# A change to a kernel

A Trainium2 kernel in raw Bass. Each change is traced through the code before it is run; then its result is given, and at the end why.

## The inputs

From the reference program:

~~~python
kernel_name = 'mk_adaln_d2_jaxref_r4_6d753e'
~~~

The reference program's inputs, by name, type and shape:

~~~text
L0_attn_X: float32 [2, 2048, 256]
L0_attn_W_q: float32 [256, 256]
L0_attn_W_k: float32 [256, 256]
L0_attn_W_v: float32 [256, 256]
L0_attn_W_o: float32 [256, 256]
L0_ffn_gate_w: float32 [8, 256]
L0_ffn_expert_w: float32 [8, 256, 256]
L0_c: float32 [2, 256]
L0_wmod: float32 [256, 1536]
L1_attn_key: float32 [512, 4, 256]
L1_attn_value: float32 [512, 4, 256]
L1_attn_u_w: float32 [512, 256]
L1_attn_u_b: float32 [512]
L1_attn_v_w: float32 [512, 256]
L1_attn_v_b: float32 [512]
L1_attn_o_w: float32 [256, 512]
L1_attn_o_b: float32 [256]
L1_attn_pos: float32 [8, 511]
L1_attn_zero: float32 [8, 1]
L1_attn_neg: float32 [8, 511]
L1_ffn_ln_w: float32 [256]
L1_ffn_Wg: float32 [256, 8]
L1_ffn_bg: float32 [8]
L1_ffn_W1a: float32 [8, 256, 1024]
L1_ffn_b1a: float32 [8, 1024]
L1_ffn_W1b: float32 [8, 256, 1024]
L1_ffn_b1b: float32 [8, 1024]
L1_ffn_W2: float32 [8, 1024, 256]
L1_ffn_b2: float32 [8, 256]
L1_c: float32 [2, 256]
L1_wmod: float32 [256, 1536]
~~~

## The kernel

This version passes the check below. Parts that the changes do not touch are left out, as marked.

~~~python
from contextlib import ExitStack
import numpy as np
import concourse.bass as bass
from concourse import mybir
F32 = mybir.dt.float32
BF16 = mybir.dt.bfloat16
I32 = mybir.dt.int32
U32 = mybir.dt.uint32
F32R = mybir.dt.float32r
ACT = mybir.ActivationFunctionType
ALU = mybir.AluOpType
AX = mybir.AxisListType
# ... lines 13 to 16 left out
CH = 512
TPC = CH // P
NCH = NTOK // CH
CPS = T // CH
NT = NTOK // P
H0, DH = 16, 16
HG = 4
NS = B * H0 // HG
JT = T // P
VW = 32
SPLIT = 3
Q_PARTS = (0, 0, 1, 1, 0, 2)
K_PARTS = (0, 1, 0, 1, 2, 0)
QROWS = DH * len(Q_PARTS)
# ... lines 31 to 55 left out
    def __init__(self, engine, sem, start=0):
        self.engine, self.sem, self.start, self.n = engine, sem, start, 0
# ... lines 58 to 65 left out
def first(i):
    return isinstance(i, int) and i == 0
def at(i, step, n):
    return slice(i * step, i * step + n) if isinstance(i, int) else bass.ds(i * step, n)
# ... lines 70 to 77 left out
    def sem(self, name):
        taken = self.nc.alloc_semaphore(name)
        Mem.of_stage.append(taken)
        return taken
# ... lines 82 to 166 left out
        for which in (GA, GB):
# ... lines 168 to 207 left out
def load_scores_rows(engine, k, s, qa, ka, loaded, groups=range(len(Q_PARTS))):
    for g in groups:
        qp, kp = Q_PARTS[g], K_PARTS[g]
        for dst, qk, part in ((qa, 0, qp), (ka, 1, kp)):
            src = k.qk_scr[qk, part][s * HG * DH:(s + 1) * HG * DH, :].rearrange("(h d) t -> d h t", h=HG)
# ... lines 213 to 215 left out
def projections(nc, a, k):
    with ExitStack() as stack:
# ... lines 218 to 225 left out
        parts = m.sb("parts", [P, 2, SPLIT, KT, CH], BF16)
# ... lines 227 to 232 left out
        h_ready, turned, hT_high, hT_ready = m.sem("a_h_ready"), m.sem("a_turned"), m.sem("a_hT_high"), m.sem("a_hT_ready")
# ... lines 234 to 239 left out
        NHG = H0 // HG
# ... lines 241 to 249 left out
        def last_chunk(i):
            return isinstance(i, int) and i == NCH - 1
        with nc.Block() as block:
            @block.sync
            def _(sp):
                def store(i):
# ... lines 256 to 258 left out
                    for hg in range(NHG):
                        sp.dma_start(
                            k.v_scr[at(b * NHG + hg, 1, 1), :, at(c, TPC, TPC), :].rearrange("s p u n -> (s p) u n"),
                            va[:, :, HG * hg:HG * hg + HG, :].rearrange("p u h n -> p u (h n)")).then_inc(va_stored, 16)
                    for qk in range(2):
                        sp.wait_ge(last_part, 2 * i + qk + 1)
                        for part in range(SPLIT):
# ... lines 266 to 273 left out
                for qk in range(2):
                    sp.wait_ge(parts_stored[qk], 16 * SPLIT * NCH)
                sp.wait_ge(va_stored, 16 * NHG * NCH)
            @block.gpsimd
            def _(pool):
                def add(i, qk):
                    pool.wait_ge(qk_taken, 4 * i + 2 * qk + 2)
                    if not first(i):
# ... lines 282 to 294 left out
                nc.gpsimd.memset(k.ka0[QROWS:QROWS + SPLIT, :, :], 1.0).then_inc(ones0_set, 1)
# ... lines 296 to 302 left out
            def _(dve):
                def norm(i):
                    c = Count(dve, own, AGGREGATE_STEPS + NORM_STEPS * i)
                    if not first(i):
                        dve.wait_ge(turned, i)
# ... lines 308 to 324 left out
                def chunk(i, par):
                    if not last_chunk(i):
                        norm(i + 1)
                    if first(i):
# ... lines 329 to 345 left out
            def _(act):
                def round_hT(i, par):
                    act.wait_ge(turned, i + 1)
                    nc.scalar.activation(hT[:, par, HI, :, :], p_t[:, :, :], ACT.Copy).then_inc(hT_high, 1)
                def take_v(i):
                    act.wait_ge(v_psum, i + 1)
                    if first(i):
# ... lines 353 to 357 left out
                def split(i, qk):
                    act.wait_ge(rot_ready, 2 * i + qk + 1)
                    if not first(i):
                        act.wait_ge(parts_stored[qk], 16 * SPLIT * i)
# ... lines 362 to 364 left out
                def load_first_stage(third):
                    if third == 0:
                        for qk in range(2):
                            act.wait_ge(parts_stored[qk], 16 * SPLIT * CPS)
# ... lines 369 to 372 left out
                def chunk(i, par):
# ... lines 374 to 376 left out
                    split(i, 0)
                    split(i, 1)
                    if isinstance(i, int) and CPS <= i < CPS + 3:
                        load_first_stage(i - CPS)
                act.wait_ge(w_loaded, 16)
                for cols in columns:
                    nc.scalar.activation(w[:, HI, :, cols], raw[:, :, cols], ACT.Copy).then_inc(w_high, 1)
                round_hT(0, 0)
                for i in range(NCH):
                    chunk(i, i % 2)
            @block.tensor
            def _(pe):
                def turn(i):
                    pe.wait_ge(h_ready, i + 1)
                    if not first(i):
                        pe.wait_ge(hT_ready, i)
                    for kt in range(KT):
                        for u in range(TPC):
                            last = nc.tensor.transpose(p_t[:, kt, u * P:(u + 1) * P], h[:, u, kt * P:(kt + 1) * P],
                                                       k.ident[:, :])
                    last.then_inc(turned, 1)
                def product(i, par, qk):
                    for s in range(2):
                        if not (first(i) and qk == 0):
                            pe.wait_ge(qk_taken, 4 * i + 2 * qk + s - 1)
                        for mb in range(KT):
                            for kt in range(KT):
                                col = (2 * qk + s) * D + mb * P
                                for wp, hp in PRODUCTS:
                                    last = nc.tensor.matmul(p_qk[:, s, mb, :], w[:, wp, kt, col:col + P], hT[:, par, hp, kt, :],
                                                            start=(kt, wp, hp) == (0, HI, HI),
                                                            stop=(kt, wp, hp) == (KT - 1, LO, HI))
                        last.then_inc(qk_psum, 1)
                def chunk(i, par):
                    pe.wait_ge(hT_ready, i + 1)
                    if first(i):
                        pe.wait_ge(w_ready, 3)
                    product(i, par, 0)
                    if not first(i):
                        pe.wait_ge(va_ready, i)
                    for u in range(TPC):
                        for kt in range(KT):
                            for wp, hp in PRODUCTS:
                                last = nc.tensor.matmul(p_v[:, u, :], hT[:, par, hp, kt, u * P:(u + 1) * P],
                                                        w[:, wp, kt, 4 * D:5 * D],
                                                        start=(kt, wp, hp) == (0, HI, HI),
                                                        stop=(kt, wp, hp) == (KT - 1, LO, HI))
                    last.then_inc(v_psum, 1)
                    if not last_chunk(i):
                        turn(i + 1)
                    product(i, par, 1)
                turn(0)
                all_chunks(pe, chunk)
UNITS = sum(TPC * (c + 1) for c in range(CPS))
NBUF = 3
def attention(nc, a, k):
    with ExitStack() as stack:
        m = Mem(nc, stack)
        NPROBS, NSCORES = 3, 3
        qa_rest = m.sb("qa", [P, NBUF - 1, HG, T], BF16)
        ka_rest = m.sb("ka", [P, NBUF - 1, HG, T], BF16)
        va_rest = m.sb("va3", [P, NBUF - 1, JT, HG * VW])
        qa = [k.qa0] + [qa_rest[:, n, :, :] for n in range(NBUF - 1)]
        ka = [k.ka0] + [ka_rest[:, n, :, :] for n in range(NBUF - 1)]
        va = [k.va0] + [va_rest[:, n, :, :] for n in range(NBUF - 1)]
        probs = m.sb("probs", [P, NPROBS, HG, CH])
        tile_max = m.sb("tile_max", [P, HG, TPC, CPS])
        row_max = m.sb("row_max", [P, HG, TPC])
        max_rest = m.sb("max_rest", [P, HG, TPC])
        max_parts = m.sb("max_parts", [P, TPC, SPLIT, HG], BF16)
        max_rows = m.sb("max_rows", [SPLIT * HG, 2, CH], BF16)
        o_sb = m.sb("o_sb", [P, CH])
        recip = m.sb("recip", [P, TPC, HG])
        p_s = m.ps("p_s", [P, NSCORES, CH])
        p_m = m.ps("p_m", [P, 2, 2, CH])
        p_o = m.ps("p_o", [P, CH])
        stage_loaded = k.stage_loaded
        scores_ready, probs_ready, probs_used = m.sem("scores_ready"), m.sem("probs_ready"), m.sem("probs_used")
# ... lines 455 to 461 stand in the diff
        sign, mag = (qa[IDLE][:, n, 0:2 * B * D].bitcast(F32).rearrange("p (b d) -> p b d", b=B) for n in range(2))
        gates_own = m.sem("b_gates_own")
# ... lines 464 to 469 stand in the diff
        assert len(max_units) == NMAX == 2 * len(units)
        diag_no = {}
        for n, (c, j) in enumerate(units):
            if j >= TPC * c:
                diag_no[n] = len(diag_no)
        DIAGS = len(diag_no)
        MAX_LEAD = 22
        MAXIMA = [(2, 1), (1, 0), (1, 0), (1, 0), (2, 1), (1, 2), (2, 1), (1, 0), (2, 0), (2, 0),
                  (2, 0), (1, 1), (1, 0), (2, 0), (2, 1), (1, 0), (2, 1), (1, 1), (1, 1), (2, 0),
                  (2, 1), (1, 0), (1, 0), (1, 1), (2, 1), (1, 1), (1, 1), (1, 0), (1, 0), (2, 1),
                  (1, 0), (2, 1), (1, 2), (2, 1), (1, 0), (2, 1), (1, 1), (1, 1), (1, 1), (1, 0)]
        assert sum(map(sum, MAXIMA)) == NMAX
        TURN_MAXIMA = {5: (2, False), 19: (3, False), 23: (0, True), 31: (1, True)}
        AFTER_O, AFTER_TURN_O = 0, 3
        assert UNITS - MAX_LEAD == 18 and AFTER_TURN_O == TPC - 1
        assert (NS - 2) % NBUF == 0
        def ends_chunk(u):
            c, i, bank, hp = max_units[u]
            return (i, bank, hp) == (TPC - 1, c, HG // 2 - 1)
        def all_stages(engine, stage):
            stage(0, 0, True, 1)
            with engine.Fori(0, (NS - 2) // NBUF) as turn:
                for n in range(1, NBUF + 1):
                    stage(NBUF * turn + n, n % NBUF, True, turn + (n + 1) // NBUF + ((n + 1) % NBUF > 0))
            stage(NS - 1, (NS - 1) % NBUF, False, 0)
        def maxima_of(n, pair, more):
            u0 = 2 * MAX_LEAD + sum(map(sum, MAXIMA[:n])) + (MAXIMA[n][0] if pair else 0)
            return [u for u in range(u0, u0 + MAXIMA[n][pair]) if u < NMAX or more]
        def maxima_turned_at(s, n, more):
            c, following = TURN_MAXIMA.get(n, (None, False))
            if c is None or following and not more:
                return None
            return (s + 1 if following else s), c
        def output_at(s, n):
            c, j = units[n]
            if j != AFTER_TURN_O or not c and first(s):
                return None
            return (s, c - 1) if c else (s - 1, CPS - 1)
        M_ORDER, S_ORDER = [], []
        for n, (c, j) in enumerate(units):
            M_ORDER += [("max", u) for pair in range(2) for u in maxima_of(n, pair, True)]
            S_ORDER += [("exp", HG * n + h) for h in range(HG)]
            if n in TURN_MAXIMA:
                S_ORDER.append(("rows", CPS * TURN_MAXIMA[n][1] + TURN_MAXIMA[n][0]))
            if j == AFTER_TURN_O:
                M_ORDER.append(("out", c - 1))
        M_AT, S_AT = {x: i for i, x in enumerate(M_ORDER)}, {x: i for i, x in enumerate(S_ORDER)}
        assert len(M_ORDER) % 2 == 0
        def m_bank(x):
            return M_AT[x] % 2
        def s_bank(x, buf):
            return (M_SHIFT * buf + S_AT[x]) % NSCORES
        M_SHIFT = len(S_ORDER) % NSCORES
        def wait_m_bank(pe, s, x, more):
            i = M_AT[x] - 2
            if i < 0:
                what, which = M_ORDER[i]
                which -= NMAX if what == "max" else CPS
                if first(s):
                    what, which = "max", 2 * MAX_LEAD + i
            else:
                what, which = M_ORDER[i]
            if first(s) and (what, which) == ("out", -1):
                what, which = M_ORDER[i - 2]
            if not more and what == "max" and which >= NMAX:
                while what == "max" and which >= NMAX:
                    i -= 2
                    what, which = M_ORDER[i]
            if what == "max":
                pe.wait_ge(max_taken, NMAX * s + which + 1)
            else:
                pe.wait_ge(att_ready, CPS * s + which + 2)
        def wait_s_bank(pe, s, x, more):
            i = S_AT[x] - NSCORES
            if i < 0 and first(s):
                if i + NSCORES < 2:
                    pe.wait_ge(max_rows_ready, i + NSCORES + 1)
                return
            if not more and S_ORDER[i][0] == "rows" and S_ORDER[i][1] >= CPS:
                i -= NSCORES
            what, which = S_ORDER[i]
            if what == "rows":
                pe.wait_ge(max_rows_ready, CPS * (s if i >= 0 else s - 1) + which + 1)
            else:
                pe.wait_ge(probs_ready, HG * UNITS * s + which + 1 - (0 if i >= 0 else HG * UNITS))
        with nc.Block(no_gpsimd_drain=True) as block:
            @block.gpsimd
            def _(pool):
                def load(s):
                    if s >= NBUF:
                        pool.wait_ge(probs_used, UNITS * (s - NBUF + 1))
                    load_scores_rows(pool, k, s, qa[s % NBUF], ka[s % NBUF], stage_loaded[s % NBUF])
                    load_values(pool, k, s, va[s % NBUF][:, :, :], stage_loaded[s % NBUF])
                def mask(s, n):
                    c, j = units[n]
                    lo = (j - TPC * c) * P
                    for h in range(HG):
                        pool.wait_ge(probs_ready, HG * (UNITS * s + n) + h + 1)
                        block_ = probs[:, (UNITS * s + n) % NPROBS, h, lo:lo + P]
                        last = nc.gpsimd.affine_select(block_, block_, pattern=[[1, P]], compare_op=ALU.is_ge, fill=0.0, base=0,
                                                       channel_multiplier=-1)
                    last.then_inc(diag_masked, 1)
                for s in range(1, NBUF):
                    load(s)
                for s in range(NS):
                    for n in diag_no:
                        mask(s, n)
                        if diag_no[n] == 2 * TPC - 1:
                            if s == 0:
                                pool.wait_ge(diag_masked, 2 * TPC)
                                for n1 in range(1, NBUF):
                                    nc.gpsimd.memset(ka[n1][QROWS:QROWS + SPLIT, :, :], 1.0).then_inc(ones_set, 1)
                                pool.wait_ge(ones_set, NBUF - 1)
                            elif s + NBUF - 1 < NS:
                                load(s + NBUF - 1)
            @block.sync
            def _(sp):
# ... lines 587 to 598 stand in the diff
                        if turned:
                            place(turned[0], (buf + TURN_MAXIMA[n][1]) % NBUF, turned[1])
                clear_last_stage(sp)
                for c in range(2):
                    place(0, 0, c)
                all_stages(sp, stage)
            @block.tensor
            def _(pe):
                def maximum(s, buf, u, at_bank):
                    c, i, bank, hp = max_units[u]
                    width = CH if bank < c else P * (i + 1)
                    for hh in range(2):
                        hd = 2 * hp + hh
                        q0 = (c * TPC + i) * P
                        last = nc.tensor.matmul(p_m[:, at_bank, hh, 0:width], qa[buf][0:QROWS, hd, q0:q0 + P],
                                                ka[buf][0:QROWS, hd, bank * CH:bank * CH + width],
                                                start=True, stop=bank < c)
                        if bank == c:
                            last = nc.tensor.matmul(p_m[:, at_bank, hh, width - P:width], k.identb[:, :],
                                                    k.masks[:, :], start=False, stop=True)
                    last.then_inc(max_scores, 1)
                def scores(s, buf, n, h, more):
                    c, j = units[n]
                    lo = max(0, j - TPC * c) * P
                    x = ("exp", HG * n + h)
                    wait_s_bank(pe, s, x, more)
                    nc.tensor.matmul(p_s[:, s_bank(x, buf), lo:CH], ka[buf][0:QROWS + SPLIT, h, j * P:(j + 1) * P],
                                     qa[buf][0:QROWS + SPLIT, h, c * CH + lo:(c + 1) * CH],
                                     start=True, stop=True).then_inc(scores_ready, 1)
                def values(s, buf, n):
                    c, j = units[n]
                    lo = max(0, j - TPC * c) * P
                    if n in diag_no:
                        pe.wait_ge(diag_masked, DIAGS * s + diag_no[n] + 1)
                    else:
                        pe.wait_ge(probs_ready, HG * (UNITS * s + n) + HG)
                    if j == 0 and (c or not first(s)):
                        pe.wait_ge(o_taken, CPS * s + c)
                    for h in range(HG):
                        last = nc.tensor.matmul(p_o[VW * h:VW * (h + 1), lo:CH], va[buf][:, j, VW * h:VW * (h + 1)],
                                                probs[:, (buf * UNITS + n) % NPROBS, h, lo:CH], start=j == 0, stop=j == TPC * (c + 1) - 1)
                    last.then_inc(probs_used, 1)
                def turn_maxima(n, at_bank):
                    pe.wait_ge(max_parts_ready, n + 1)
                    rows = p_s[:, at_bank, :].bitcast(BF16)
                    for i in range(TPC):
                        last = nc.tensor.transpose(rows[0:SPLIT * HG, i * P:(i + 1) * P],
                                                   max_parts[:, i, :, :].rearrange("p s h -> p (s h)"), k.identb[:, :])
                    last.then_inc(max_turned, 1)
                def turn_outputs(s, c, at_bank):
                    pe.wait_ge(o_taken, CPS * s + c + 1)
                    for u in range(TPC):
                        last = nc.tensor.transpose(p_m[:, at_bank, 0, u * P:(u + 1) * P], o_sb[:, u * P:(u + 1) * P],
                                                   k.ident[:, :])
                    last.then_inc(o_turned, 1)
                def stage(s, buf, more, loads):
# ... lines 655 to 661 stand in the diff
                            scores(s, buf, n, 2 * pair, more)
                            scores(s, buf, n, 2 * pair + 1, more)
                            if pair:
                                if n:
                                    values(s, buf, n - 1)
                                elif not first(s):
                                    values(s - 1, (buf - 1) % NBUF, UNITS - 1)
                            for u in maxima_of(n, pair, more):
                                if u == NMAX:
                                    pe.wait_ge(stage_loaded[nbuf], 16 * LOADS * loads)
                                wait_m_bank(pe, s, ("max", u), more)
                                if u < NMAX:
                                    maximum(s, buf, u, m_bank(("max", u)))
                                else:
                                    maximum(s + 1, nbuf, u - NMAX, m_bank(("max", u)))
                        turned = maxima_turned_at(s, n, more)
                        if turned:
                            x = ("rows", CPS * TURN_MAXIMA[n][1] + TURN_MAXIMA[n][0])
                            wait_s_bank(pe, s, x, more)
                            turn_maxima(CPS * turned[0] + turned[1], s_bank(x, buf))
                        out = output_at(s, n)
                        if out:
                            x = ("out", c - 1)
                            wait_m_bank(pe, s, x, more)
                            turn_outputs(*out, m_bank(x))
                pe.wait_ge(k.stage0_loaded, 16 * LOADS)
                for u in range(2 * MAX_LEAD):
                    if u >= 2:
                        pe.wait_ge(max_taken, u - 1)
                    maximum(0, 0, u, u % 2)
                    if ends_chunk(u):
                        turn_maxima(max_units[u][0], max_units[u][0])
                all_stages(pe, stage)
                values(NS - 1, (NS - 1) % NBUF, UNITS - 1)
                pe.wait_ge(att_ready, CPS * NS)
                pe.wait_ge(max_taken, NMAX * NS)
                turn_outputs(NS - 1, CPS - 1, 0)
            @block.scalar
            def _(act):
                def exponentials(s, buf, n):
                    c, j = units[n]
                    lo = max(0, j - TPC * c) * P
                    if n >= NPROBS or not first(s):
                        act.wait_ge(probs_used, UNITS * s + n - NPROBS + 1)
                    for h in range(HG):
                        act.wait_ge(scores_ready, HG * (UNITS * s + n) + h + 1)
                        nc.scalar.activation(probs[:, (buf * UNITS + n) % NPROBS, h, lo:CH],
                                             p_s[:, s_bank(("exp", HG * n + h), buf), lo:CH], ACT.Exp,
                                             scale=DH ** -0.5).then_inc(probs_ready, 1)
                def take_o(s, c, n_last):
                    act.wait_ge(probs_used, UNITS * s + n_last + 1)
                    nc.scalar.activation(o_sb[:, :], p_o[:, :], ACT.Copy).then_inc(o_taken, 1)
# ... lines 714 to 720 stand in the diff
                    for n, (c, j) in enumerate(units):
                        exponentials(s, buf, n)
                        if j == AFTER_O and c:
                            take_o(s, c - 1, n - 1)
                        elif j == AFTER_O and not first(s):
                            take_o(s - 1, CPS - 1, UNITS - 1)
                        turned = maxima_turned_at(s, n, more)
                        if turned:
                            at_bank = s_bank(("rows", CPS * TURN_MAXIMA[n][1] + TURN_MAXIMA[n][0]), buf)
                            take_rows(CPS * turned[0] + turned[1], turned[1], at_bank)
                for c in range(2):
                    take_rows(c, c, c)
                all_stages(act, stage)
                take_o(NS - 1, CPS - 1, UNITS - 1)
            @block.vector
            def _(dve):
                def take_max(s, u, at_bank):
                    c, i, bank, hp = max_units[u]
                    width = CH if bank < c else P * (i + 1)
                    dve.wait_ge(max_scores, NMAX * s + u + 1)
                    nc.vector.tensor_reduce(out=tile_max[:, 2 * hp:2 * hp + 2, i, bank], in_=p_m[:, at_bank, :, 0:width],
                                            op=ALU.max, axis=AX.X).then_inc(max_taken, 1)
                def split_max(s, c):
                    n = CPS * s + c
                    step = Count(dve, own, MAX_OWN * n)
                    dve.wait_ge(max_taken, NMAX * s + sum(ends_chunk(u) * (u + 1) for u in range(NMAX) if max_units[u][0] == c))
                    if not first(n):
                        dve.wait_ge(max_turned, n)
                    part = [max_parts[:, :, q, :].rearrange("p i h -> p h i") for q in range(SPLIT)]
                    step.step(nc.vector.tensor_reduce(out=row_max[:, :, :], in_=tile_max[:, :, :, 0:c + 1],
                                                      op=ALU.max, axis=AX.X))
                    step.step(nc.vector.tensor_scalar(part[0], row_max[:, :, :], -1.0, None, ALU.mult))
                    step.step(nc.vector.scalar_tensor_tensor(out=max_rest[:, :, :], in0=row_max[:, :, :], scalar=-1.0,
                                                             in1=part[0], op0=ALU.mult, op1=ALU.subtract))
                    step.step(nc.vector.tensor_copy(part[1], max_rest[:, :, :]))
                    nc.vector.tensor_tensor(part[2], max_rest[:, :, :], part[1], ALU.subtract).then_inc(max_parts_ready, 1)
                    assert step.n == MAX_OWN
                def divide(s, c, at_bank):
                    n = CPS * s + c
                    b = s // (H0 // HG)
                    dve.wait_ge(o_turned, n + 1)
                    o = p_m[:, at_bank, 0, :].rearrange("p (u h w) -> p u h w", u=TPC, h=HG)
                    nc.vector.reciprocal(recip[:, :, :], o[:, :, :, DH]).then_inc(recip_ready, 1)
                    dve.wait_ge(recip_ready, n + 1)
                    nc.vector.tensor_tensor(
                        k.x[:, at(b * JT + c * TPC, 1, TPC), at(s % (H0 // HG), HG * DH, HG * DH)]
                        .rearrange("p u (h d) -> p u h d", h=HG),
                        o[:, :, :, 0:DH], recip[:, :, :].unsqueeze(3).to_broadcast([P, TPC, HG, DH]),
                        ALU.mult).then_inc(att_ready, 1)
                def stage(s, buf, more, loads):
                    for n, (c, j) in enumerate(units):
                        for pair in range(2):
                            for u in maxima_of(n, pair, more):
                                of, v = (s, u) if u < NMAX else (s + 1, u - NMAX)
                                take_max(of, v, m_bank(("max", u)))
                                if ends_chunk(v):
                                    split_max(of, max_units[v][0])
                        out = output_at(s, n)
                        if out:
                            divide(*out, m_bank(("out", c - 1)))
                nc.vector.memset(recip[:, :, :], 0.0).then_inc(att_ready, 1)
                for u in range(2 * MAX_LEAD):
                    take_max(0, u, u % 2)
                    if ends_chunk(u):
                        split_max(0, max_units[u][0])
                all_stages(dve, stage)
                dve.wait_ge(probs_used, UNITS * (NS - 2) + 1)
                guard_gates(nc, k, Count(dve, gates_own), sign, mag)
                divide(NS - 1, CPS - 1, 0)
class ExpertWeights:
    def __init__(self, nc, m):
        self.raw, self.raw_gate = m.sb("c_raw", [P, KT, E0 * D]), m.sb("c_raw_gate", [P, KT, E0])
        self.w = m.sb("w_expert", [P, 2, KT, E0 * D], F32R)
        self.gate = m.sb("w_gate0", [P, 2, KT, E0], F32R)
        self.iota = m.sb("iota_e", [P, E0])
    def bank(self, x, bank):
        return x[:, :, bank * CH:(bank + 1) * CH]
BANKS = E0 * D // CH
def output_projection(nc, a, k, ew):
    with ExitStack() as stack:
        m = Mem(nc, stack)
        w = m.sb("wo", [P, KT, D])
        xin = m.sb("o_xin", [P, 2, TPC, D])
        still = m.sb("o_still", [P, 2, TPC, D])
        aT = m.sb("o_aT", [P, 2, KT, CH])
        gated = m.sb("o_gated", [P, TPC, D])
        p_t = m.ps("o_pt", [P, 2, KT, CH])
        p_o = m.ps("o_po", [P, 2, TPC, D])
        w_loaded, still_ready = m.sem("o_w_loaded"), m.sem("o_still_ready")
        x_loaded = [m.sem(f"o_x_loaded{n}") for n in range(2)]
        turned, aT_ready, product = m.sem("o_turned_"), m.sem("o_aT_ready"), m.sem("o_product")
        scaled, x1_ready = m.sem("o_scaled"), m.sem("o_x1_ready")
# ... lines 813 to 816 left out
        with nc.Block() as block:
# ... lines 818 to 844 left out
            def _(act):
                def keep(i):
                    if i >= 2:
                        act.wait_ge(turned, i - 1)
                    nc.scalar.activation(still[:, i % 2, :, :], k.x[:, rows_of(i), :], ACT.Copy).then_inc(still_ready, 1)
                def copy(i):
                    act.wait_ge(turned, i + 1)
# ... lines 852 to 868 left out
            def _(pe):
                def turn(i):
# ... lines 871 to 877 left out
                    last.then_inc(turned, 1)
# ... lines 879 to 902 left out
def top1_experts(nc, a, k, ew):
    EPB = E0 // BANKS
    HALF = E0 // 2
    with ExitStack() as stack:
# ... lines 907 to 918 left out
        turned, hT_high, hT_ready, gate_psum = m.sem("c_turned"), m.sem("c_hT_high"), m.sem("c_hT_ready"), m.sem("c_gate_psum")
# ... lines 920 to 932 left out
        with nc.Block() as block:
# ... lines 934 to 937 left out
            def _(pool):
# ... lines 939 to 943 left out
                def tile(t, par, more):
                    if more == 2:
                        scale(t + 2, par)
                    if not first(t):
# ... lines 948 to 952 left out
                    if not first(t):
# ... lines 954 to 961 left out
            def _(act):
                def round_hT(t, par):
                    act.wait_ge(turned, t + 1)
                    nc.scalar.activation(hT[:, par, HI, :, :], p_t[:, :, :], ACT.Copy).then_inc(hT_high, 1)
                def tile(t, par, more):
                    if more:
                        round_hT(t + 1, 1 - par)
                    if not first(t):
# ... lines 970 to 978 left out
            def _(pe):
                def turn(t, par):
                    pe.wait_ge(h_ready, t + 1)
                    if not first(t):
# ... lines 983 to 985 left out
                    last.then_inc(turned, 1)
# ... lines 987 to 992 left out
                def choose(t, par):
                    pe.wait_ge(hT_ready, t + 1)
                    if not first(t):
                        pe.wait_ge(onehot_ready, t)
                    product(p_g[:, :], t, par, lambda part, kt: gate[:, part, kt, :], gate_psum)
                def experts(t, par, bank):
                    if first(t):
# ... lines 1000 to 1016 left out
            def _(dve):
# ... lines 1018 to 1046 left out
                def tile(t, par, more):
# ... lines 1048 to 1059 left out
                    if not first(t):
# ... lines 1061 to 1071 left out
def layer1(nc, a, k):
    with ExitStack() as stack:
# ... lines 1074 to 1131 left out
        turned, copied = m.sem("l_turned"), m.sem("l_copied")
# ... lines 1133 to 1166 left out
        with nc.Block(no_gpsimd_drain=True) as block:
# ... lines 1168 to 1249 left out
            def _(act):
# ... lines 1251 to 1257 left out
                def scale_h(j):
                    act.wait_ge(inv_ready, j + 1)
                    if j >= 2:
                        act.wait_ge(turned, turn_no[1, j - 2] + 1)
# ... lines 1262 to 1276 left out
                def copy(which, j):
                    act.wait_ge(turned, turn_no[which, j] + 1)
# ... lines 1279 to 1342 left out
            def _(pe):
                def turn(which, j):
# ... lines 1345 to 1354 left out
                    last.then_inc(turned, 1)
# ... lines 1356 to 1685 left out
def routed_experts(nc, a, k):
    with ExitStack() as stack:
# ... lines 1688 to 1707 left out
        turned, xT_high, xT_ready = m.sem("f_turned"), m.sem("f_xT_high"), m.sem("f_xT_ready")
# ... lines 1709 to 1731 left out
        with nc.Block(no_gpsimd_drain=True) as block:
            @block.sync
            def _(sp):
                def load(t):
                    size, par = SIZES[t], t % 2
                    if t:
                        sp.wait_ge(turned, t)
# ... lines 1739 to 1764 left out
            def _(pe):
                def turn(t):
# ... lines 1767 to 1773 left out
                    last.then_inc(turned, 1)
# ... lines 1775 to 1814 left out
            def _(act):
                def round_x(t):
                    act.wait_ge(turned, t + 1)
# ... lines 1818 to 1924 left out
                        pool.indirect_dma_start(out=k.y_rows[:, :],
                                                out_offset=bass.IndirectOffsetOnAxis(ap=y_to[:, t % 3, u:u + 1], axis=0),
                                                in_=y[:, u, :], in_offset=None).then_inc(y_stored, 16)
                for t in range(NTILES):
                    for q, (which, n) in enumerate(pieces):
                        if which == 1:
                            pool.wait_ge(w_high, PIECES * t + q + 1)
                            nc.gpsimd.tensor_tensor(piece_part(q, LO), piece_raw(q, t % 2), piece_part(q, HI),
                                                    ALU.subtract).then_inc(w1_ready, 1)
                    if t:
                        scatter(t - 1)
                scatter(NTILES - 1)
                pool.wait_ge(y_stored, 16 * blocks_to[NTILES])
def combine(nc, a, k, out):
    with ExitStack() as stack:
        m = Mem(nc, stack)
        ys = m.sb("g_ys", [P, 2, NT, D])
        res = m.sb("g_res", [P, NT, D])
        loaded, stored = [m.sem(f"g_loaded{i}") for i in range(NCH)], m.sem("g_stored")
        weighed, summed, gated, done = (m.sem("g_" + n) for n in ("weighed", "summed", "gated", "done"))
        def rows_of(i):
            return slice(i * TPC, (i + 1) * TPC)
        with nc.Block() as block:
            @block.sync
            def _(sp):
                for i in range(NCH):
                    for q in range(2):
                        row = q * SECOND + 1 + i * CH
                        sp.dma_start(ys[:, q, rows_of(i), :], k.y_rows[row:row + CH, :].rearrange("(u p) d -> p u d", p=P)
                                     ).then_inc(loaded[i], 16)
                clear_last_stage(sp)
                for i in range(NCH):
                    sp.wait_ge(done, i + 1)
                    sp.dma_start(out[i * CH:(i + 1) * CH, :].rearrange("(u p) d -> p u d", p=P), res[:, rows_of(i), :]
                                 ).then_inc(stored, 16)
                sp.wait_ge(stored, 16 * NCH)
            @block.scalar
            def _(act):
                for i in range(NCH):
                    act.wait_ge(loaded[i], 16 * 2)
                    for t in range(i * TPC, (i + 1) * TPC):
                        nc.scalar.activation(res[:, t, :], ys[:, 0, t, :], ACT.Copy, scale=k.weights[:, 0, t:t + 1]
                                             ).then_inc(weighed, 1)
            @block.vector
            def _(dve):
                for i in range(NCH):
                    rows = res[:, rows_of(i), :]
                    for t in range(i * TPC, (i + 1) * TPC):
                        dve.wait_ge(weighed, t + 1)
                        nc.vector.scalar_tensor_tensor(out=res[:, t, :], in0=ys[:, 1, t, :], scalar=k.weights[:, 1, t:t + 1],
                                                       in1=res[:, t, :], op0=ALU.mult, op1=ALU.add).then_inc(summed, 1)
                    dve.wait_ge(summed, (i + 1) * TPC)
                    nc.vector.tensor_tensor(rows, rows, k.mod(1, i // CPS, GB), ALU.mult).then_inc(gated, 1)
                    dve.wait_ge(gated, i + 1)
                    nc.vector.tensor_tensor(rows, rows, k.x[:, rows_of(i), :], ALU.add).then_inc(done, 1)
class Kept:
    def __init__(self, nc, m):
        self.ident = m.sb("ident", [P, P])
        self.identb = m.sb("identb", [P, P], BF16)
        self.masks = m.sb("masks", [P, P], BF16)
        self.mods = [None, m.sb("mods1", [P, B, 6, D])]
        self.stats = m.sb("stats", [P, NT, 6])
        self.mean, self.ve, self.rstd = m.sb("mean", [P, NT]), m.sb("ve", [P, NT]), m.sb("rstd", [P, NT])
        self.spread, self.neghalf = m.sb("spread", [P, NT]), m.sb("neghalf", [P, NT])
        self.x = m.sb("x", [P, NT, D])
        self.constants_loaded, self.stage0_loaded = m.sem("constants_loaded"), m.sem("stage0_loaded")
        self.y_stored, self.scattered = m.sem("y_stored"), m.sem("x_scattered")
        self.stage_loaded = [m.sem(f"stage_loaded{n}") for n in range(NBUF)]
        self.x_loaded = [m.sem(f"x_loaded{b}") for b in range(B)]
        self.power_set, self.ve_ready, self.rstd_ready = m.sem("power_set"), m.sem("ve_ready"), m.sem("rstd_ready")
        self.scaled, self.x2_ready = m.sem("c_scaled"), m.sem("c_x2_ready")
        self.weights = m.sb("weights", [P, 2, NT])
        self.slots = m.sb("slots", [P, 2, NT], U32)
        self.owners, self.rows = m.sb("owners", [P, NTILES], I32), m.sb("rows", [P, NTILES], I32)
        self.tails = m.sb("tails", [P, E1], I32)
        self.owner_ids = m.sb("owner_ids", [P, NTILES])
        def dram(name, shape, dt=F32):
            return nc.dram_tensor(name, shape, dt, kind="Internal").ap()
# ... lines 2003 to 2009 stand in the diff
        return self.mods[layer][:, at(b, 1, 1), which, :].to_broadcast([P, TPC, D])
    def mod1(self, layer, b, which):
        return self.mods[layer][:, at(b, 1, 1), which, :].rearrange("p o d -> p (o d)")
def end_stage(nc):
    for sem in Mem.cleared:
        nc.release_semaphore(sem)
    Mem.of_stage, Mem.cleared = [], Mem.of_stage
def clear_last_stage(sp):
    for sem in Mem.cleared:
        sp.sem_clear(sem)
def program(nc, a, out):
    Mem.cleared = []
    with ExitStack() as stack:
        m = Mem(nc, stack)
        k = Kept(nc, m)
        Mem.of_stage = []
        with ExitStack() as block0:
            k.mods[0] = Mem(nc, block0).sb("mods0", [P, B, 6, D])
            modulation(nc, a, k)
            end_stage(nc)
            with ExitStack() as first_stage:
                f = Mem(nc, first_stage)
                k.qa0, k.ka0 = f.sb("qa0", [P, HG, T], BF16), f.sb("ka0", [P, HG, T], BF16)
                k.va0 = f.sb("va0", [P, JT, HG * VW])
                projections(nc, a, k)
                end_stage(nc)
                attention(nc, a, k)
                end_stage(nc)
            with ExitStack() as both:
                ew = ExpertWeights(nc, Mem(nc, both))
                output_projection(nc, a, k, ew)
                end_stage(nc)
                top1_experts(nc, a, k, ew)
                end_stage(nc)
        layer1(nc, a, k)
        end_stage(nc)
        routed_experts(nc, a, k)
        end_stage(nc)
        combine(nc, a, k, out)
def lay_out(inputs):
    g = {n: np.asarray(v) for n, v in inputs.items()}
    swap = np.arange(D) ^ 1
    a = {"x": g["L0_attn_X"].reshape(NTOK, D)}
    for n in range(2):
        a[f"cT{n}"] = g[f"L{n}_c"].T.reshape(KT, P, B).transpose(1, 0, 2)
        a[f"wmod{n}"] = g[f"L{n}_wmod"]
    wq, wk, wv = (g[f"L0_attn_W_{c}"] for c in "qkv")
    a["wqkv"] = np.concatenate([wq.T, wq[swap].T, wk.T, wk[swap].T, wv.T], axis=1)
    a["woT"] = g["L0_attn_W_o"].T
    a["expertT"] = g["L0_ffn_expert_w"].transpose(2, 0, 1).reshape(D, E0 * D)
    a["gateT"] = g["L0_ffn_gate_w"].T
    a["iota8"] = np.tile(np.arange(E0, dtype=np.float32) - E0, (P, 1))
    a["w_uv"] = np.concatenate([g["L1_attn_u_w"].T, g["L1_attn_v_w"].T], axis=1)
    a["b_uv"] = np.concatenate([g["L1_attn_u_b"], g["L1_attn_v_b"]]).reshape(2 * FB1, P).T
    a["o_wT"] = g["L1_attn_o_w"].T
    a["o_b"] = g["L1_attn_o_b"]
    heads = np.stack([g["L1_attn_zero"][:, 0], g["L1_attn_pos"][:, 0], g["L1_attn_neg"][:, 0]])
    a["toep"] = np.repeat(heads, F1 // heads.shape[1], axis=1).reshape(3, FB1, P).transpose(2, 0, 1)
    a["ln_w"], a["Wg"], a["bg"] = g["L1_ffn_ln_w"], g["L1_ffn_Wg"], g["L1_ffn_bg"]
    a["W1a"], a["W1b"], a["W2"], a["b2"] = g["L1_ffn_W1a"], g["L1_ffn_W1b"], g["L1_ffn_W2"], g["L1_ffn_b2"]
    b1 = np.concatenate([g["L1_ffn_b1a"], g["L1_ffn_b1b"]], axis=1)
    a["b1"] = b1.reshape(E1, 2 * FB, P).transpose(0, 2, 1)
    a["before"] = np.triu(np.ones((P, P), np.float32), 1)
    a["ones"] = np.ones((P, P), np.float32)
    lin, whole, lone = [], 0, 0
    for size in SIZES:
        lin.append(2 * whole if size == ST else 2 * WHOLE + lone)
        whole, lone = whole + (size == ST), lone + (size == HT)
    experts = np.arange(E1)
    table = np.concatenate([lin, np.multiply(lin, HT), experts * REGION, experts, experts])
    token_no = np.arange(P)[:, None] + np.arange(NT) * P + 1
    a["tile_table"] = np.concatenate([np.tile(table, (P, 1)), token_no], axis=1).astype(np.float32)
    theta = np.power(np.float32(10000.0), np.float32(-2.0) * np.arange(DH // 2, dtype=np.float32) / np.float32(DH))
    angle = (np.arange(T, dtype=np.float32)[:, None] * theta[None, :]).T.repeat(2, axis=0)
    sign = np.where(np.arange(DH) % 2 == 0, -1, 1).astype(np.float32)[:, None]
    a["trig"] = np.stack([np.tile(np.cos(angle), (P // DH, 1)), np.tile(sign * np.sin(angle), (P // DH, 1))], axis=1)
    a["ident"] = np.eye(P, dtype=np.float32)
# ... lines 2087 to 2099 left out
~~~

## The check

Each version is built for the chip and then run in the instruction-level simulator with its race detector on. The run must end, and the outputs must be finite and agree with the reference within bounds. A version can fail by a data race, a semaphore race, a deadlock, NaN or inf, wrong values, a read of memory that it has not written, or a refusal by the build. The simulator fills memory that was never written with NaN and refuses most reads of bytes that still belong to an earlier tile.

## Change 1, to the kernel above

~~~diff
--- before.py
+++ after.py
@@ -455,7 +455,7 @@
         diag_masked = m.sem("diag_masked")
         max_scores, max_taken = m.sem("max_scores"), m.sem("max_taken")
         max_parts_ready, max_turned, max_rows_ready = m.sem("max_parts_ready"), m.sem("max_turned"), m.sem("max_rows_ready")
-        max_stored, max_placed = m.sem("max_stored"), m.sem("max_placed")
+        max_placed = m.sem("max_placed")
         o_taken, o_turned, att_ready = m.sem("o_taken"), m.sem("o_turned"), m.sem("att_ready")
         ones_set, own, recip_ready = m.sem("ones_set"), m.sem("b_own"), m.sem("recip_ready")
         IDLE = (NS - 1 + 1) % NBUF
@@ -464,6 +464,7 @@
         LOADS = 2 * len(Q_PARTS) + 1
         NMAX = 2 * UNITS
         MAX_OWN = 4
+        PLACED = 16 * SPLIT
         units = [(c, j) for c in range(CPS) for j in range(TPC * (c + 1))]
         max_units = [(c, i, bank, hp) for c in range(CPS) for i in range(TPC) for bank in range(c + 1)
                      for hp in range(HG // 2)]
@@ -587,12 +588,9 @@
                 def place(s, buf, c):
                     n = CPS * s + c
                     sp.wait_ge(max_rows_ready, n + 1)
-                    sp.dma_start(k.max_scr[c % 2], max_rows[:, c % 2, :]).then_inc(max_stored, 16)
-                    sp.wait_ge(max_stored, 16 * n + 16)
-                    if not first(n):
-                        sp.wait_ge(max_placed, 16 * n)
-                    sp.dma_start(qa[buf][QROWS:QROWS + SPLIT, :, c * CH:(c + 1) * CH],
-                                 k.max_scr[c % 2].rearrange("(o h) t -> o h t", o=SPLIT)).then_inc(max_placed, 16)
+                    for o in range(SPLIT):
+                        sp.dma_start(qa[buf][QROWS + o:QROWS + o + 1, :, c * CH:(c + 1) * CH],
+                                     max_rows[o * HG:(o + 1) * HG, c % 2, :]).then_inc(max_placed, 16)
                 def stage(s, buf, more, loads):
                     for n in range(UNITS):
                         turned = maxima_turned_at(s, n, more)
@@ -655,7 +653,7 @@
                     nbuf = (buf + 1) % NBUF
                     for n, (c, j) in enumerate(units):
                         if j == 0:
-                            pe.wait_ge(max_placed, 16 * (CPS * s + c + 1))
+                            pe.wait_ge(max_placed, PLACED * (CPS * s + c + 1))
                             if c == 0 and not first(s):
                                 pe.wait_ge(ones_set, NBUF - 1)
                         for pair in range(2):
@@ -714,7 +712,7 @@
                 def take_rows(n, c, at_bank):
                     act.wait_ge(max_turned, n + 1)
                     if not (isinstance(n, int) and n < 2):
-                        act.wait_ge(max_stored, 16 * (n - 1))
+                        act.wait_ge(max_placed, PLACED * (n - 1))
                     nc.scalar.activation(max_rows[:, c % 2, :], p_s[:, at_bank, :].bitcast(BF16)[0:SPLIT * HG, 0:CH],
                                          ACT.Copy).then_inc(max_rows_ready, 1)
                 def stage(s, buf, more, loads):
@@ -2003,7 +2001,6 @@
         self.qk_rows = dram("qk_scr", [2 * SPLIT * B * D, T], BF16)
         self.v_scr = dram("v_scr", [NS, P, JT, HG * VW])
         self.x_slots, self.y_rows = dram("x_slots", [NSLOT, SW]), dram("y_rows", [YROWS, D])
-        self.max_scr = dram("max_scr", [2, SPLIT * HG, CH], BF16)
         self.qk_scr = {(qk, part): self.qk_rows[(qk * SPLIT + part) * B * D:(qk * SPLIT + part + 1) * B * D, :]
                        for qk in range(2) for part in range(SPLIT)}
     def mod(self, layer, b, which):
~~~

### Trace

1. The diff, hunk by hunk.
- Hunk 1 drops semaphore `max_stored`; `max_placed` stays.
- Hunk 2 adds `PLACED = 16 * SPLIT`, which is 48 with SPLIT = 3.
- Hunk 3, `place` on the sync engine: the store to `k.max_scr`, the wait on it, the `max_placed >= 16 * n` wait and the one load become three SBUF to SBUF DMAs. Each adds 16 to `max_placed`. They read `max_rows[o*4:(o+1)*4, c%2, :]` and write row `QROWS + o` of `qa[buf]`.
- Hunk 4 changes the PE wait at j == 0 to `PLACED * (CPS*s + c + 1)`.
- Hunk 5 changes ACT `take_rows(n)` to wait `max_placed >= PLACED * (n - 1)` from n = 2 on.
- Hunk 6 removes the DRAM tensor `max_scr`.

2. The sizes. The assert `UNITS - MAX_LEAD == 18` with MAX_LEAD = 22 gives UNITS = 40. TPC = 4 follows from `AFTER_TURN_O == TPC - 1`, so 4·(1+2+3+4) = 40 and CPS = 4. Units of c = 0 are n = 0..3, c = 1 are 4..11, c = 2 are 12..23, and c = 3 are 24..39. QROWS = 16·6 = 96, so the rows written are 96, 97 and 98.

3. Are the bytes copied the right ones? `max_rows` has SPLIT*HG = 12 partitions, ordered `(s h)` by the transpose of `max_parts[...].rearrange("p s h -> p (s h)")`. The old load used `"(o h) t -> o h t"`: row o, head h, column t. The new copy for o takes partitions 4o..4o+3 and lands them as h = 0..3 in partition 96+o. The element order h then t is the same. Each DMA carries 4·512 bf16 values, and the three cover all 12 rows.

4. Is the operand pair legal? The destination is `[1, 4, 512]`, dim 0 being one partition. The source is `[4, 512]`, dim 0 being four partitions, each stepping one row. Neither side steps partitions in a later dim, which is the form the Trainium skill's DMA page says mis-addresses. Both are bf16, so no cast is needed on the sync queue. The two shapes differ in rank while the counts agree at 2048. The Trainium skill does not say whether the builder demands equal shapes. This remains a risk of a refusal, not a finding.

5. Who else used the removed names? `max_stored` was used in `place` and `take_rows`, both rewritten. `max_scr` was used only in `place` among the printed lines. The left-out parts cannot be checked.

6. The waits removed from `place`: `max_stored >= 16*n+16` guarded the DRAM bounce and has no object now. `max_placed >= 16 * n` for n > 0 did something further. It held DMA n back until all earlier placements had landed, so only one group was outstanding on `max_placed`. What replaces it? Only `sp.wait_ge(max_rows_ready, n + 1)` stands in front of the new DMAs.

7. Does `max_rows_ready` imply that placement n-1 landed? For n = 1, the sync engine runs `for c in range(2): place(0, 0, c)`. ACT runs `for c in range(2): take_rows(c, c, c)`, and for n < 2 the `max_placed` wait is skipped. ACT waits only on `max_turned` >= 1 and >= 2. Those come from the PE prologue, `for u in range(2 * MAX_LEAD)` with 44 units. Chunk 0 has 4·1·2 = 8 units and ends at u = 7. Chunk 1 has 4·2·2 = 16 and ends at u = 23. Both `turn_maxima` calls are in the prologue, where the PE waits on `max_taken`, `stage0_loaded` and `max_parts_ready`, never on `max_placed`. DVE `split_max(0,1)` waits on `max_taken` and `max_turned >= 1`. No link runs from placement 0's completion to placement 1's issue.

8. So six DMAs can be outstanding: three of placement 0 (total 48) and three of placement 1 (up to 96). The first PE wait in stage 0 at n = 0, c = 0 is `max_placed >= 48*(0+0+1) = 48`. It can be met by 32 from placement 0's first two DMAs plus 16 from one of placement 1's, with row 98 of `qa0` columns 0..511 not yet written. Does one queue order them? The Trainium skill's DMA page says completion is not FIFO per issuing engine, and that two DMAs in flight sharing one semaphore let a wait pass before the earlier has fully landed. Issue order on sync closes nothing.

9. The three DMAs within one group also share the semaphore, but the wait asks for their full sum, 48. That part alone would be sound if no later group could contribute.

10. Does the same occur later? In stage s, unit 5 turns maxima number 4s+2. By then the PE passed its unit 4 wait for 48·(4s+2), so placement 4s+1 is nominally done. Unit 19 turns 4s+3 after the unit 12 wait for 48·(4s+3). Unit 23 turns 4s+4 before the unit 24 wait for 48·(4s+4), so is placement 4s+3 known complete? ACT `take_rows(4s+4)` waits 48·(4s+3), which covers up to 4s+2 only. Placement 4s+4 may therefore be issued while 4s+3 is in flight, and the unit 24 wait has the same ambiguity. Unit 31 turns 4s+5 with `take_rows` waiting 48·(4s+4), so 4s+4 can be in flight beside it. The next stage's first wait, 48·(4s+5), is ambiguous again.

11. `take_rows` as reader guard: `max_rows[:, 0]` is rewritten at n = 2 after `max_placed >= 48`. With placement 1 issued, that count may come from its increments while a DMA of placement 0 still reads. Is it closed by the PE's chain? The turn of n = 2 follows the PE wait for 96 at unit 4, where placement 2 is not yet issued. 96 is then all of placements 0 and 1, so that overwrite is in fact ordered through `max_turned`. The ACT wait value itself, 48, still admits different increments.

12. Overwriting `qa[buf]` rows 96..98 for the next stage: placement s+1 follows maxima computed after `stage_loaded[nbuf]`. That load in turn waited `probs_used >= UNITS*(s-NBUF+1)` for its stage. The old readers of that buffer are done, and this is unchanged.

13. Weighing. The data mapping and counts total correctly. The fault is the loss of the one-group-outstanding order on `max_placed`. It appears at the PE's first wait for 48, with placements 0 and 1 unordered by any printed line, and it is structural rather than dependent on timing. The matching data race of `scores` on row 98 is its consequence: the wait that should guard it is the ambiguous one. A refusal over the `[1,4,512]` against `[4,512]` shapes would come earlier but rests on nothing shown. The forecast is that the run is stopped for a semaphore race on `max_placed`.

Verdict before the run: it fails with a semaphore race (chance of passing: 10 in 100).

### Result

The version failed with a semaphore race.

~~~text
SemaphoreRace: PE (I-2966) waits for semaphore $151 max_placed >= 48, which can be met by SP (I-2650) (incremented it to 16), SP (I-2651) (incremented it to 32), SP (I-2652) (incremented it to 48) and also by SP (I-2654) (incremented it to 64), SP (I-2655) (incremented it to 80), SP (I-2656) (incremented it to 96): on hardware the wait may pass after either.
~~~

## Trying a fix

Steps 6 to 8 found this fault: the PE's `max_placed >= 48` can be met by SP I-2650 to I-2652 of placement 0 or by I-2654 to I-2656 of placement 1, since change 1 dropped the wait in `place` that kept one group outstanding.

~~~diff
--- before.py
+++ after.py
@@ -589,4 +589,6 @@
                     n = CPS * s + c
                     sp.wait_ge(max_rows_ready, n + 1)
+                    if not first(n):
+                        sp.wait_ge(max_placed, PLACED * n)
                     for o in range(SPLIT):
                         sp.dma_start(qa[buf][QROWS + o:QROWS + o + 1, :, c * CH:(c + 1) * CH],
~~~

Placement n now starts only after all 48·n earlier increments, so every later increment is ordered after those that a PE or ACT wait counts. That also covers the later cases of step 10. The wait needs only DMAs already issued, so it adds no cycle. A data race hidden behind the first fault remains possible, but the direct copies keep the reader and writer waits in place. The build already accepted their shapes, so a pass is likely. Chance of passing: 92 in 100.

The patched version passed the check.

The run confirms that one wait per placement suffices in the simulator; it was not run on a chip. This cures the fault and leaves the direct copies whole. It gives up the overlap of placements 0 and 1, and of the later pairs in step 10. `take_rows` could supply the same order by waiting for `PLACED * n` from n = 1 on, which would hold ACT until the placement before has landed (not run).

## Why change 1 failed

The message names two sets of increments that can meet the same wait. By the page that step 8 cites, completion is not FIFO per issuing engine, and DMAs in flight that share a semaphore can let a wait pass early. Before the change, `sp.wait_ge(max_placed, 16 * n)` ordered each placement after the completion of all earlier ones. A chip could be harmed: `scores` could read rows 96 to 98 of `qa0` before they land (not run).

The trace in hindsight. Steps 6 to 8 decided it: the removed wait, the missing link between placements 0 and 1, and the mixed count at 48. Step 11's closing remark that 48 "still admits different increments" names no further hazard: ACT first waits for `max_turned` >= 3, which follows the PE's wait for 96 at unit 4, so all six increments are in by then. Step 4 left the shapes `[1, 4, 512]` against `[4, 512]` open. The failing version reached the simulator with them and the patched version passed with them, which settles the build. Step 5 left open other uses of the removed names; the build raised none. The later ambiguities of step 10, at unit 24 and at the next stage's first wait, recount correctly. No run shows them alone, and the restored wait removes them too. Steps 10 and 11 missed one consequence: ACT's `take_rows(4s+5)` waits for 48·(4s+4), which increments of placement 4s+4 can help to meet while placement 4s+3 still reads the same half of `max_rows`, and the PE's unit 24 wait does not close this, since it waits for the same count. The restored wait closes that case as well.

To carry over. When a DMA chain is shortened, list every removed wait that kept one group outstanding on a counting semaphore. For each wait on a partial total, check that every increment it does not count is ordered after the wait or after the increments it counts, or give groups that overlap separate semaphores.
